# Separate completion semaphores for the last quad's carried attention blocks in a hand-synchronised two-layer graph-attention kernel

A Trainium2 kernel in raw Bass, reviewed for correctness before it was run.

## The reference

~~~python
import numpy as np
import jax
import jax.numpy as jnp
def _softmax(x, axis=-1):
    return jax.nn.softmax(x, axis=axis)
def _gelu(x):
    return jax.nn.gelu(x, approximate=True)
def _silu(x):
    return jax.nn.silu(x)
def _sigmoid(x):
    return jax.nn.sigmoid(x)
def _layernorm(x, axis=-1, eps=1e-5):
    m = jnp.mean(x, axis=axis, keepdims=True)
    v = jnp.var(x, axis=axis, keepdims=True)
    return (x - m) / jnp.sqrt(v + eps)
def _scatter_add(tgt, idx, src, axis=0):
    return tgt.at[idx].add(src)
def _segment_sum(src, seg, n):
    return jax.ops.segment_sum(src, seg, n)
kernel_name = 'mk_adj_resnorm_d2_adj_512_904aca'
def setup_inputs(seed: int = 0):
    np.random.seed(seed)
    _w = jnp.asarray
    def _rec_inputs():
        import jax
        import jax.numpy as jnp
        _gk = jax.random.key(seed)
        x = -0.0002928 + 1 * jax.random.normal(jax.random.fold_in(_gk, 1), (128, 128, 512), jnp.float32)
        _a = jax.random.bernoulli(jax.random.fold_in(_gk, 2), 0.0625, (128, 128))
        _a = jnp.logical_or(_a, jnp.swapaxes(_a, -1, -2))
        _a = jnp.logical_or(_a, jnp.eye(128, dtype=bool))
        _af = _a.astype(jnp.float32)
        adj = _af
        return x, adj
    x, adj = _rec_inputs()
    def _L0_gnn_setup():
        import jax, jax.numpy as jnp
        import numpy as np
        B, N, D, H = (4, 2048, 512, 8)
        HD = D // H
        key = jax.random.key(seed)
        ks = jax.random.split(key, 10)
        x = jax.random.normal(ks[0], (B, N, D), dtype=jnp.float32)
        adj = (jax.random.uniform(ks[1], (N, N)) < 0.1).astype(jnp.float32)
        s = 1.0 / np.sqrt(D)
        Wq = jax.random.normal(ks[2], (D, D), dtype=jnp.float32) * s
        Wk = jax.random.normal(ks[3], (D, D), dtype=jnp.float32) * s
        Wv = jax.random.normal(ks[4], (D, D), dtype=jnp.float32) * s
        Wo = jax.random.normal(ks[5], (D, D), dtype=jnp.float32) * s
        bq = jnp.zeros((D,), jnp.float32)
        bk = jnp.zeros((D,), jnp.float32)
        bv = jnp.zeros((D,), jnp.float32)
        bo = jnp.zeros((D,), jnp.float32)
        return {'x': x, 'adj': adj, 'Wq': Wq, 'bq': bq, 'Wk': Wk, 'bk': bk, 'Wv': Wv, 'bv': bv, 'Wo': Wo, 'bo': bo}
    _L0_gnn_all = _L0_gnn_setup()
    _L0_gnn_in = {k: v for k, v in _L0_gnn_all.items() if k in ('Wq', 'bq', 'Wk', 'bk', 'Wv', 'bv', 'Wo', 'bo', )}
    del _L0_gnn_all
    def _L1_gnn_setup():
        import jax, jax.numpy as jnp
        import numpy as np
        B, N, D = (4, 2048, 512)
        H, HD = (8, 64)
        key = jax.random.key(seed)
        ks = jax.random.split(key, 6)
        x = jax.random.normal(ks[0], (B, N, D), dtype=jnp.float32)
        adj = (jax.random.uniform(ks[1], (N, N)) < 0.1).astype(jnp.float32)
        adj = jnp.maximum(adj, jnp.eye(N, dtype=jnp.float32))
        s = 0.02
        Wq = jax.random.normal(ks[2], (D, H * HD), dtype=jnp.float32) * s
        Wk = jax.random.normal(ks[3], (D, H * HD), dtype=jnp.float32) * s
        Wv = jax.random.normal(ks[4], (D, H * HD), dtype=jnp.float32) * s
        bq = jnp.zeros((H * HD,), dtype=jnp.float32)
        bk = jnp.zeros((H * HD,), dtype=jnp.float32)
        bv = jnp.zeros((H * HD,), dtype=jnp.float32)
        return {'x': x, 'adj': adj, 'Wq': Wq, 'bq': bq, 'Wk': Wk, 'bk': bk, 'Wv': Wv, 'bv': bv}
    _L1_gnn_all = _L1_gnn_setup()
    _L1_gnn_in = {k: v for k, v in _L1_gnn_all.items() if k in ('Wq', 'bq', 'Wk', 'bk', 'Wv', 'bv', )}
    del _L1_gnn_all
    return {
        "x": x,
        "adj": adj,
        "L0_gnn_Wq": _L0_gnn_in["Wq"],
        "L0_gnn_bq": _L0_gnn_in["bq"],
        "L0_gnn_Wk": _L0_gnn_in["Wk"],
        "L0_gnn_bk": _L0_gnn_in["bk"],
        "L0_gnn_Wv": _L0_gnn_in["Wv"],
        "L0_gnn_bv": _L0_gnn_in["bv"],
        "L0_gnn_Wo": _L0_gnn_in["Wo"],
        "L0_gnn_bo": _L0_gnn_in["bo"],
        "L1_gnn_Wq": _L1_gnn_in["Wq"],
        "L1_gnn_bq": _L1_gnn_in["bq"],
        "L1_gnn_Wk": _L1_gnn_in["Wk"],
        "L1_gnn_bk": _L1_gnn_in["bk"],
        "L1_gnn_Wv": _L1_gnn_in["Wv"],
        "L1_gnn_bv": _L1_gnn_in["bv"],
    }
def reference(x, adj, L0_gnn_Wq, L0_gnn_bq, L0_gnn_Wk, L0_gnn_bk, L0_gnn_Wv, L0_gnn_bv, L0_gnn_Wo, L0_gnn_bo, L1_gnn_Wq, L1_gnn_bq, L1_gnn_Wk, L1_gnn_bk, L1_gnn_Wv, L1_gnn_bv):
    import jax
    import jax.numpy as jnp
    def _L0_gnn_ref(x, adj, Wq, bq, Wk, bk, Wv, bv, Wo, bo):
        import jax, jax.numpy as jnp
        import numpy as np
        B, N, D, H = (4, 2048, 512, 8)
        HD = D // H
        b, n, d = x.shape
        q = (x @ Wq + bq).reshape(b, n, H, HD)
        k = (x @ Wk + bk).reshape(b, n, H, HD)
        v = (x @ Wv + bv).reshape(b, n, H, HD)
        scores = jnp.einsum('bqhd,bkhd->bhqk', q, k) / jnp.sqrt(jnp.float32(HD))
        scores = scores + (1.0 - adj)[None, None, :, :] * -1000000000.0
        attn = jax.nn.softmax(scores, axis=-1)
        out = jnp.einsum('bhqk,bkhd->bqhd', attn, v).reshape(b, n, d)
        return out @ Wo + bo
    def _L1_gnn_ref(x, adj, Wq, bq, Wk, bk, Wv, bv):
        import jax, jax.numpy as jnp
        import numpy as np
        B, N, D = (4, 2048, 512)
        H, HD = (8, 64)
        b, n, _ = x.shape
        q = (x @ Wq + bq).reshape(b, n, H, HD)
        k = (x @ Wk + bk).reshape(b, n, H, HD)
        v = (x @ Wv + bv).reshape(b, n, H, HD)
        scores = jnp.einsum('bihd,bjhd->bhij', q, k) / jnp.sqrt(jnp.float32(HD))
        mask = jnp.where(adj == 0, jnp.float32(-1000000000.0), jnp.float32(0.0))
        scores = scores + mask[None, None, :, :]
        weights = jax.nn.softmax(scores, axis=-1)
        out = jnp.einsum('bhij,bjhd->bihd', weights, v)
        return out.reshape(b, n, H * HD)
    x = _layernorm(x + _L0_gnn_ref(x, adj, L0_gnn_Wq, L0_gnn_bq, L0_gnn_Wk, L0_gnn_bk, L0_gnn_Wv, L0_gnn_bv, L0_gnn_Wo, L0_gnn_bo), axis=-1)
    x = _layernorm(x + _L1_gnn_ref(x, adj, L1_gnn_Wq, L1_gnn_bq, L1_gnn_Wk, L1_gnn_bk, L1_gnn_Wv, L1_gnn_bv), axis=-1)
    return x
_drawn_inputs = setup_inputs
def setup_inputs(seed=0):
    import zlib
    import numpy as np
    out = dict(_drawn_inputs(seed))
    spreads = {'L0_gnn_bq': (0.0, 0.276),
     'L0_gnn_bk': (0.0, 0.8),
     'L0_gnn_bv': (0.0, 0.1),
     'L0_gnn_bo': (0.0, 0.1),
     'L1_gnn_bq': (0.0, 0.8),
     'L1_gnn_bk': (0.0, 0.8),
     'L1_gnn_bv': (0.0, 0.1)}
    factors = {}
    for name, (base, spread) in spreads.items():
        noise = np.random.default_rng([zlib.crc32(name.encode()), seed]).standard_normal(out[name].shape)
        drawn = base * np.exp(spread * noise) if base else spread * noise
        out[name] = jnp.asarray(drawn.astype(out[name].dtype))
    for name, factor in factors.items():
        out[name] = (out[name] * factor).astype(out[name].dtype)
    return out
~~~

## The kernel before

This version failed with a semaphore race:

~~~text
SemaphoreRace: SP (I-4752) increments semaphore 159:at1_in0 from 1984 to 2000 and is not ordered after DVE (I-37031)'s wait for it >= 1984, which can be met by Activation (I-26962) (incremented it to 1936), Activation (I-26963) (incremented it to 1952), Activation (I-26964) (incremented it to 1968), Activation (I-26965) (incremented it to 1984) and also by Activation (I-26963) (incremented it to 1952), Activation (I-26964) (incremented it to 1968), Activation (I-26965) (incremented it to 1984) and this update: on hardware the wait may pass after either.
~~~

Parts that the change does not touch are left out, as marked.

~~~python
from contextlib import ExitStack
import concourse.bass as bass
from concourse import mybir
F32 = mybir.dt.float32
F32R = mybir.dt.float32r
ALU = mybir.AluOpType
ACT = mybir.ActivationFunctionType
P = 128
NODES = 128
D = 512
H = 8
HD = D // H
NC = D // P
QB = 4
T = QB * NODES
SCALE = 1.0 / 8.0
EPS = 1e-5
SQ = 32
BLK = P // SQ
MASKED = -1000000000.0
BIG = 3.0e38
FIRST = ["k0", "q0", "v0", "o0"]
SECOND = ["k1", "q1", "v1"]
assert HD * 2 == P and NC * 2 == H and QB * NODES == 512
def adj_resnorm_kernel(nc, x_tok, x_feat, adj, wts, biases, out):
    G = x_feat.shape[0]
    with ExitStack() as ctx:
        def sb(name, shape, dt=F32):
            return ctx.enter_context(nc.sbuf_tensor(name, shape, dt))
        def sem(name):
            return ctx.enter_context(nc.semaphore(name))
        x1_tok = nc.dram_tensor("x1_tok", (G, QB, NODES, D), F32, kind="Internal").ap()
        x1_feat = nc.dram_tensor("x1_feat", (G, QB, P, BLK, NC * SQ), F32, kind="Internal").ap()
        w_next = {n: nc.dram_tensor(f"w_next_{n}", (D, D), F32, kind="Internal").ap() for n in SECOND}
        slots = ["k", "q", "v", "o"]
        w_hi = {n: sb(f"w_hi_{n}", [P, NC, D], F32R) for n in slots}
        w_lo = {n: sb(f"w_lo_{n}", [P, NC, D], F32R) for n in slots}
        xt_hi = [sb(f"xt_hi{i}", [P, NC, T], F32R) for i in range(2)]
        xt_lo = [sb(f"xt_lo{i}", [P, NC, T], F32R) for i in range(2)]
        x_raw = [sb(f"x_raw{i}", [P, D]) for i in range(2)]
        q_all = sb("q_all", [P, NC, T])
        k_all = sb("k_all", [P, NC, T])
        v_first = [sb(f"v_first{i}", [P, D]) for i in range(2)]
        v_other = [sb(f"v_other{b}", [P, D]) for b in range(1, QB)]
        prob = [sb(f"prob{b}", [P, 2, NC, NODES]) for b in range(QB)]
        turned = [sb(f"turned{i}", [P, BLK, 2 * NC * SQ]) for i in range(2)]
        prob_t = [sb(f"prob_t{b}", [P, BLK, 2 * NC * SQ]) for b in range(QB)]
        at_hi = [sb(f"at_hi{b}", [P, NC, NODES], F32R) for b in range(QB)]
        at_lo = [sb(f"at_lo{b}", [P, NC, NODES], F32R) for b in range(QB)]
        x_res = [sb(f"x_res{b}", [P, D]) for b in range(QB)]
        x1 = [sb(f"x1_{i}", [P, D]) for i in range(2)]
        x1_turned = [sb(f"x1_turned{i}", [P, D]) for i in range(2)]
        x1_bias = [sb(f"x1_bias{i}", [P, D]) for i in range(2)]
        mask = [sb(f"mask{l}", [P, NODES]) for l in range(2)]
        bo_row = sb("bo_row", [P, D])
        bv1_row = sb("bv1_row", [P, D])
        bq_col = [sb(f"bq_col{l}", [P, NC]) for l in range(2)]
        bk_col = [sb(f"bk_col{l}", [P, NC]) for l in range(2)]
        bv0_col = sb("bv0_col", [P, NC])
        neg_max = [sb(f"neg_max{b}", [P, 2, NC]) for b in range(QB)]
        row_sum = [sb(f"row_sum{b}", [P, 2, NC]) for b in range(QB)]
        inv_sum = [sb(f"inv_sum{b}", [P, 2, NC]) for b in range(QB)]
        norm = sb("norm", [P, QB, 10])
        stats = [norm[:, b, 0:6] for b in range(QB)]
        mean_var = [norm[:, b, 6:8] for b in range(QB)]
        var_eps = [norm[:, b, 8:9] for b in range(QB)]
        rstd = [norm[:, b, 9:10] for b in range(QB)]
        minus_half = sb("minus_half", [P, 1])
        first_raw = x_raw + x1_bias
        landing = [t[:].rearrange("p a b c -> p (a b c)") for t in prob] + \
                  [t[:].rearrange("p a b -> p (a b)") for t in prob_t]
        ring = [ctx.enter_context(nc.psum_tensor(f"ring{i}", [P, 512], F32)) for i in range(8)]
        K_BANK = [7, 4, 5, 6]
        V_BANK = [7, 4, 5, 6]
        w_in = [sem(f"w_in{i}") for i in range(8)]
        w_next_out = sem("w_next_out")
        w_next_in = {n: [sem(f"w_next_in_{n}{h}") for h in range(2)] for n in SECOND}
        w_hi_set = sem("w_hi_set")
        w_lo_set = sem("w_lo_set")
        cols_in = sem("cols_in")
        rows_in = sem("rows_in")
        small_in = sem("small_in")
        consts_set = sem("consts_set")
        mask_step = sem("mask_step")
        bv_split = sem("bv_split")
        bv_wo_done = sem("bv_wo_done")
        bo_set = sem("bo_set")
        raw_in = [sem(f"raw_in{b}") for b in range(QB)]
        x_hi_act = sem("x_hi_act")
        x_hi_set = sem("x_hi_set")
        x_lo_first = sem("x_lo_first")
        x_lo_set = sem("x_lo_set")
        x_in = [sem(f"x_in{b}") for b in range(QB)]
        x_res_set = sem("x_res_set")
        k_done = sem("k_done")
        q_done = sem("q_done")
        v_done = sem("v_done")
        k_set = sem("k_set")
        q_set = sem("q_set")
        v_set = sem("v_set")
        score_done = sem("score_done")
        masked_set = sem("masked_set")
        exp_set = sem("exp_set")
        inv_set = sem("inv_set")
        norm_set = sem("norm_set")
        turned_set = sem("turned_set")
        prob_t_in = [sem(f"prob_t_in{b}") for b in range(QB)]
        att_done = sem("att_done")
        at_hi_set = sem("at_hi_set")
        at_lo_set = sem("at_lo_set")
        wo_done = sem("wo_done")
        at1_blocks_set = sem("at1_blocks_set")
        at1_in = [sem(f"at1_in{b}") for b in range(QB)]
        sum_set = sem("sum_set")
        sum_pool = sem("sum_pool")
        stats_set = sem("stats_set")
        mean_set = sem("mean_set")
        eps_set = sem("eps_set")
        rstd_set = sem("rstd_set")
        ln_set = sem("ln_set")
        ln_pool = sem("ln_pool")
        x1_turned_set = sem("x1_turned_set")
        x1_bias_set = sem("x1_bias_set")
        x1_feat_out = [sem(f"x1_feat_out{i}") for i in range(2)]
        x1_tok_out = [sem(f"x1_tok_out{i}") for i in range(2)]
        y_out = [sem(f"y_out{b}") for b in range(QB)]
        X_BEFORE = -2
        LAST = 2 * G - 1
        N0 = QB * G
        def need(eng, semaphore, value):
            if not isinstance(value, int) or value > 0:
                eng.wait_ge(semaphore, value)
        def half(t, h):
            return t[:, 2 * h:2 * h + 2, :].rearrange("p c n -> p (c n)")
        def columns(t, h):
            return t[:, :, 2 * P * h:2 * P * (h + 1)]
        def key_landing(h):
            return landing[h].rearrange("p (c n) -> p c n", c=NC)
        def features(t, b):
            return t[:, :, b * NODES:(b + 1) * NODES].rearrange("p c (r t) -> p r c t", r=BLK)
        def raw_view(t):
            return t[:].rearrange("p (r c t) -> p r c t", r=BLK, c=NC)
        def layer_of(quad):
            return quad // G if 0 <= quad < 2 * G else None
        def v_of(quad, b):
            return v_first[quad % 2] if b == 0 else v_other[b - 1]
        END_VALUES = {(LAST - 1, 1): 7, (LAST - 1, 2): 0, (LAST - 1, 3): 1,
                      (LAST, 0): 6, (LAST, 1): 7, (LAST, 2): 1, (LAST, 3): 6}
        END_ATTENTION = {(LAST - 1, 0): 2, (LAST - 1, 1): 3, (LAST - 1, 2): 4, (LAST - 1, 3): 5,
                         (LAST, 0): 0, (LAST, 1): 2, (LAST, 2): 3, (LAST, 3): 4}
        def key_bank(s, m):
            return 4 + m if s == LAST else K_BANK[m]
        def value_bank(s, b):
            return END_VALUES.get((s, b), V_BANK[b])
        def att_bank(a, b):
            return END_ATTENTION.get((a, b), b)
        def score_bank(b, e):
            return ring[2 * b + e][:].rearrange("p (c n) -> p c n", c=NC)
        def by_head(t):
            return t.rearrange("p n (e c q) -> p e c n q", e=2, c=NC)
        def raw_of(quad, b):
            return x1[b - 2] if quad >= G + 3 and b >= 2 else x_raw[b % 2]
        def blocks1(a, b):
            return (x_raw + x1)[b] if a == LAST else (x1_bias + x1_turned)[b]
        def res_of(a, b):
            return k_all[:, b, :] if a == LAST else x_res[b][:]
        def turned_of(a, b):
            if a == LAST and b >= 2:
                return prob[b - 2][:].rearrange("p a c n -> p (a c n)").rearrange("p (n k) -> p n k", n=BLK)
            return turned[b % 2][:]
        def attention_turned(a, b):
            rows = q_all[:, b, :] if a == LAST else at_lo[b][:].rearrange("p c n -> p (c n)").bitcast(F32)
            return rows.rearrange("p (r c f) -> p r c f", r=BLK, c=NC)
        def carry_attention(eng, a, b):
            if a == LAST:
                eng.wait_ge(score_done, 2 * QB * (LAST + 1))
            else:
                eng.wait_ge(sum_set, QB * a + b - 3)
            eng.wait_ge(at1_blocks_set, QB * (a - G) + b + 1)
            for n in range(BLK):
                eng.dma_start(attention_turned(a, b)[:, n].rearrange("p c f -> p (c f)"),
                              blocks1(a, b)[n * SQ:(n + 1) * SQ].rearrange("p (n k) -> p n k", n=BLK)
                              ).then_inc(at1_in[b], 16)
        def store_y(eng, a, b):
            if a == LAST - 1 and b >= 2:
                eng.wait_ge(ln_pool, b - 1)
            else:
                eng.wait_ge(ln_set, QB * a + b + (1 if a < LAST else -1))
            eng.dma_start(out[a - G, b], blocks1(a, b)[:]).then_inc(y_out[b], 16)
        block = ctx.enter_context(nc.Block())
        @block.sync
        def _(sp):
            def load_weight(n, h, to, landed):
                sp.dma_start(to.rearrange("p (c n) -> p c n", c=2),
                             wts[n].rearrange("(c p) n -> p c n", p=P)[:, 2 * h:2 * h + 2, :]).then_inc(landed, 16)
            def load_next(n, h):
                sp.dma_start(w_lo[n[0]][:, 2 * h:2 * h + 2, :].bitcast(F32),
                             w_next[n].rearrange("(c p) n -> p c n", p=P)[:, 2 * h:2 * h + 2, :]
                             ).then_inc(w_next_in[n][h], 16)
            def load_raw(s, b, layer):
                if layer == 0:
                    src = x_feat[s, b]
                else:
                    src = x1_feat[s - G, b].rearrange("p r k -> p (r k)")
                    sp.wait_ge(x1_feat_out[b % 2], 64 * (2 * (s - G) + b // 2 + 1))
                if s <= G + 2 or s == G + 3 and b < 2:
                    if s == 1 and b == 0:
                        sp.wait_ge(x_lo_set, 1)
                    elif s == 1 and b == 1:
                        sp.wait_ge(x_lo_first, 1)
                    else:
                        sp.wait_ge(x_lo_set, X_BEFORE + QB * s + b - 1)
                elif s == G + 3:
                    sp.wait_ge(x1_turned_set, N0)
                    sp.wait_ge(x1_bias_set, N0)
                else:
                    sp.wait_ge(x_lo_set, X_BEFORE + QB * s + b - 3)
                sp.dma_start(raw_of(s, b)[:], src).then_inc(raw_in[b], 16)
            def load_res(a, b):
                if a == LAST:
                    sp.wait_ge(score_done, 2 * QB * (LAST + 1))
                else:
                    need(sp, ln_set, QB * a + b - 3)
                if a < G:
                    src = x_tok[a, b]
                else:
                    src = x1_tok[a - G, b]
                    sp.wait_ge(x1_tok_out[b % 2], 16 * (2 * (a - G) + b // 2 + 1))
                sp.dma_start(res_of(a, b), src).then_inc(x_in[b], 16)
            def turn_probs(a, b):
                need(sp, att_done, QB * a + b - 3)
                sp.wait_ge(turned_set, 2 * (QB * a + b) + 2)
                for n in range(BLK):
                    sp.dma_start(prob_t[b][:, n], turned_of(a, b)[n * SQ:(n + 1) * SQ]).then_inc(prob_t_in[b], 16)
            def store_x1(a, b):
                sp.wait_ge(x1_turned_set, QB * a + b + 1)
                to = x1_feat[a, b].rearrange("(f n) r k -> f n r k", n=BLK)
                for r in range(BLK):
                    sp.dma_start(to[:, :, r, :],
                                 x1_turned[b % 2][r * SQ:(r + 1) * SQ, :].rearrange("p (n k) -> p n k", n=BLK)
                                 ).then_inc(x1_feat_out[b % 2], 16)
                sp.wait_ge(x1_bias_set, QB * a + b + 1)
                sp.dma_start(x1_tok[a, b], x1_bias[b % 2][:]).then_inc(x1_tok_out[b % 2], 16)
            def finished(f, b):
                if layer_of(f) == 0:
                    store_x1(f, b)
                else:
                    store_y(sp, f, b)
                if f + 1 < LAST:
                    load_res(f + 1, b)
            def step(s):
                a, f = s - 1, s - 2
                la, lf, nxt = layer_of(a), layer_of(f), layer_of(s + 1)
                early = 4 if s + 1 >= G + 3 else 2
                if nxt is not None:
                    for b in range(early):
                        load_raw(s + 1, b, nxt)
                if la is not None:
                    turn_probs(a, 2)
                if lf is not None:
                    finished(f, 0)
                    finished(f, 1)
                if la is not None:
                    turn_probs(a, 3)
# ... lines 265 to 338 left out
        def _(pe):
# ... lines 340 to 384 left out
            def step(s):
# ... lines 386 to 388 left out
                if lp is not None:
# ... lines 390 to 397 left out
                    for m in range(NC):
                        if m == 0:
                            need(pe, masked_set, 2 * QB * s)
                        else:
                            need(pe, v_set, QB * a + m + 1)
                        if first and m % 2 == 0:
# ... lines 404 to 406 left out
                    if first or turn:
                        pe.wait_ge(w_hi_set, 4 if first else 12)
                        pe.wait_ge(w_lo_set, 4 if first else 12)
                    for m in range(NC):
                        if s == 1:
# ... lines 412 to 417 left out
                    if first or turn:
                        pe.wait_ge(w_hi_set, 6 if first else 14)
                        pe.wait_ge(w_lo_set, 6 if first else 14)
                    pe.wait_ge(k_set, NC * s + NC)
                    values(s, 0)
# ... lines 423 to 491 left out
        def _(act):
# ... lines 493 to 516 left out
            def values_out(s, b):
                act.wait_ge(v_done, QB * s + b + 1)
                need(act, att_done, QB * (s - 1) + b + 1 if b > 0 else QB * (s - 2) + 1)
                act.activation(v_of(s, b)[:], ring[value_bank(s, b)][:], ACT.Copy).then_inc(v_set, 1)
            def exps(a, b):
# ... lines 522 to 600 left out
        def _(dve):
# ... lines 602 to 605 left out
                                  ).then_inc(w_lo_set, 1)
            def key_low(h):
                dve.wait_ge(w_hi_set, h + 1)
                dve.tensor_tensor(columns(w_lo["k"], h), key_landing(h), columns(w_hi["k"], h).bitcast(F32), ALU.subtract
                                  ).then_inc(w_lo_set, 1)
            def first_x_low(b):
                dve.wait_ge(x_hi_act, (b + 1) // 2)
                dve.tensor_tensor(features(xt_lo[0], b), raw_view(first_raw[b]), features(xt_hi[0], b).bitcast(F32),
                                  ALU.subtract).then_inc(x_lo_first, 1)
            def second_low(i):
                n = SECOND[i // 2][0]
                dve.wait_ge(w_hi_set, 9 + i)
                dve.tensor_tensor(half(w_lo[n], i % 2), half(w_lo[n], i % 2).bitcast(F32),
                                  half(w_hi[n], i % 2).bitcast(F32), ALU.subtract).then_inc(w_lo_set, 1)
            def x_high(s, b, raw):
                need(dve, v_done, QB * s - QB)
                dve.wait_ge(raw_in[b], 16 * (s + 1))
                dve.tensor_copy(features(xt_hi[s % 2], b), raw_view(raw)).then_inc(x_hi_set, 1)
            def constants():
                dve.wait_ge(small_in, 16 * 5)
                dve.tensor_scalar(mask[0][:], mask[0][:], -1.0, 1.0, ALU.mult, ALU.add).then_inc(mask_step, 1)
                dve.wait_ge(mask_step, 1)
                dve.tensor_scalar(mask[0][:], mask[0][:], MASKED / SCALE, None, ALU.mult).then_inc(mask_step, 1)
                dve.tensor_scalar(mask[1][:], mask[1][:], 0.0, MASKED / SCALE, ALU.is_equal, ALU.mult
                                  ).then_inc(mask_step, 1)
                dve.wait_ge(mask_step, 3)
                wide = bv0_col[:].unsqueeze(2).to_broadcast([P, NC, NODES])
                dve.tensor_copy(at_hi[0][:], wide).then_inc(bv_split, 1)
                dve.wait_ge(bv_split, 1)
                dve.tensor_tensor(at_lo[0][:], wide, at_hi[0][:].bitcast(F32), ALU.subtract).then_inc(bv_split, 1)
            def add_bias_product():
                dve.wait_ge(bv_wo_done, 1)
                dve.wait_ge(rows_in, 16 * 2)
                dve.tensor_tensor(bo_row[:], ring[0][:], bo_row[:], ALU.add
                                  ).then_inc(bo_set, 1)
            def mask_scores(s, b, layer):
                need(dve, turned_set, 2 * (QB * s + b) - 6)
                for i in range(2):
                    dve.wait_ge(score_done, 2 * (QB * s + b) + i + 1)
                    for n in range(NC):
                        last = dve.tensor_tensor_reduce(prob[b][:, i, n, :], score_bank(b, i)[:, n, :],
                                                        mask[layer][:], -SCALE, BIG, ALU.add, ALU.min,
                                                        neg_max[b][:, i, n:n + 1])
                    last.then_inc(masked_set, 1)
            def invert_sums(a, b):
                for i in range(2):
                    dve.wait_ge(exp_set, 2 * (QB * a + b) + i + 1)
                    dve.reciprocal(inv_sum[b][:, i, :], row_sum[b][:, i, :]).then_inc(inv_set, 1)
            def turn_blocks(a, b):
                if a == LAST and b >= 2:
                    dve.wait_ge(turned_set, 2 * (QB * a + b) - 2)
                elif b >= 2:
                    dve.wait_ge(prob_t_in[b - 2], 64 * (a + 1))
                else:
                    need(dve, prob_t_in[b + 2], 64 * a)
                for i in range(2):
                    dve.wait_ge(norm_set, 2 * (QB * a + b) + i + 1)
                    dve.transpose(by_head(turned_of(a, b))[:, i],
                                  prob[b][:, i].rearrange("p h (n k) -> p h n k", k=SQ)).then_inc(turned_set, 1)
            def attention_low(a, b):
                dve.wait_ge(at_hi_set, QB * a + b + 1)
                dve.tensor_tensor(at_lo[b][:].rearrange("p c n -> p (c n)"), ring[b][:],
                                  at_hi[b][:].rearrange("p c n -> p (c n)").bitcast(F32), ALU.subtract
                                  ).then_inc(at_lo_set, 1)
            def residual0(a, b):
                dve.wait_ge(wo_done, QB * a + b + 1)
                dve.wait_ge(x_res_set, QB * a + b + 1)
                dve.tensor_tensor(x_res[b][:], ring[b][:], x_res[b][:], ALU.add).then_inc(sum_set, 1)
            def turn_attention(a, b):
                dve.wait_ge(att_done, QB * a + b + 1)
                if a == LAST:
                    dve.wait_ge(x_lo_set, X_BEFORE + QB * (a + 1))
                elif a > G:
                    dve.wait_ge(y_out[b], 16 * (a - G))
                elif b < 2:
                    dve.wait_ge(x1_tok_out[b], 16 * 2 * G)
                else:
                    dve.wait_ge(x1_feat_out[b - 2], 64 * 2 * G)
                dve.transpose(blocks1(a, b)[:].rearrange("p (n c f) -> p c n f", n=BLK, c=NC),
                              ring[att_bank(a, b)][:].rearrange("p (c q n) -> p c n q", c=NC, n=BLK)).then_inc(at1_blocks_set, 1)
            def residual1(a, b):
                dve.wait_ge(at1_in[b], 64 * (a - G + 1))
                dve.wait_ge(x_in[b], 16 * (a + 1))
                total = res_of(a, b).rearrange("p (c r f) -> p r c f", c=NC, r=BLK)
                dve.tensor_tensor(total, attention_turned(a, b), total, ALU.add).then_inc(sum_set, 1)
            def statistics(a, b, summed, value):
                done = QB * a + b + 1
                dve.wait_ge(summed, value)
                dve.bn_stats(stats[b], res_of(a, b)).then_inc(stats_set, 1)
                dve.wait_ge(stats_set, done)
                dve.bn_aggr(mean_var[b], stats[b]).then_inc(mean_set, 1)
                dve.wait_ge(mean_set, done)
                dve.tensor_scalar(var_eps[b], mean_var[b][:, 1:2], EPS, None, ALU.add).then_inc(eps_set, 1)
            def normalise(a, b):
                done = QB * a + b + 1
                dve.wait_ge(rstd_set, done)
                if a < G:
                    need(dve, x1_turned_set, done - 2)
                    need(dve, x1_bias_set, done - 2)
                    rows = x1[b % 2]
                else:
                    dve.wait_ge(at1_in[b], 64 * (a - G + 1))
                    rows = blocks1(a, b)
                dve.tensor_scalar(rows[:], res_of(a, b), mean_var[b][:, 0:1], rstd[b],
                                  ALU.subtract, ALU.mult).then_inc(ln_set, 1)
            def turn_x1(a, b):
                dve.wait_ge(ln_set, QB * a + b + 1)
                need(dve, x1_feat_out[b % 2], 64 * (2 * a + b // 2))
                dve.transpose(x1_turned[b % 2][:], x1[b % 2][:]).then_inc(x1_turned_set, 1)
            def finish_start(f, b):
                if layer_of(f) == 0:
                    residual0(f, b)
                else:
                    residual1(f, b)
                statistics(f, b, sum_set, QB * f + b + 1)
            def finish_end(f, b):
                normalise(f, b)
                if layer_of(f) == 0:
                    turn_x1(f, b)
            def end_of_program():
                a = LAST - 1
                for b in range(3):
                    mask_scores(LAST, b, 1)
                invert_sums(LAST, 0)
                mask_scores(LAST, 3, 1)
                invert_sums(LAST, 1)
                turn_blocks(LAST, 0)
                turn_attention(a, 0)
                turn_blocks(LAST, 1)
                turn_attention(a, 1)
                invert_sums(LAST, 2)
                turn_attention(a, 2)
                turn_attention(a, 3)
                turn_blocks(LAST, 2)
                invert_sums(LAST, 3)
                turn_blocks(LAST, 3)
                turn_attention(LAST, 0)
                finish_start(a, 0)
                turn_attention(LAST, 1)
                finish_end(a, 0)
                statistics(a, 1, sum_pool, 1)
                turn_attention(LAST, 2)
                finish_end(a, 1)
                residual1(a, 2)
                turn_attention(LAST, 3)
                statistics(a, 2, sum_set, QB * a + 2)
                statistics(a, 3, sum_pool, 2)
                statistics(LAST, 0, sum_pool, 3)
                statistics(LAST, 1, sum_pool, 4)
                finish_end(LAST, 0)
                residual1(LAST, 2)
                statistics(LAST, 2, sum_set, QB * a + 3)
                finish_end(LAST, 1)
                residual1(LAST, 3)
                statistics(LAST, 3, sum_set, QB * a + 4)
                finish_end(LAST, 2)
                finish_end(LAST, 3)
            def step(s):
                a, f = s - 1, s - 2
                lp, la, lf = layer_of(s), layer_of(a), layer_of(f)
                if lf is not None:
                    finish_start(f, 0)
                    finish_start(f, 1)
                if la is not None:
                    invert_sums(a, 3)
                    turn_blocks(a, 2)
                if lf is not None:
                    finish_end(f, 0)
                    finish_end(f, 1)
                    finish_start(f, 2)
                    finish_start(f, 3)
                if la is not None:
                    turn_blocks(a, 3)
                if lf is not None:
                    finish_end(f, 2)
                    finish_end(f, 3)
                if s == 0:
                    first_low(6)
                    first_low(7)
                if s + 1 <= LAST:
                    for b in range(QB if s > 0 else 2):
                        x_high(s + 1, b, raw_of(s + 1, b))
                if s == LAST:
                    end_of_program()
                    return
                if lp is not None:
                    mask_scores(s, 0, lp)
                    mask_scores(s, 1, lp)
                    mask_scores(s, 2, lp)
                    invert_sums(s, 0)
                    mask_scores(s, 3, lp)
                    if s == 0:
                        x_high(1, 2, raw_of(1, 2))
                        x_high(1, 3, raw_of(1, 3))
                    invert_sums(s, 1)
                for b in range(QB):
                    if la == 0:
                        attention_low(a, b)
                    elif la == 1:
                        turn_attention(a, b)
                    if lp is not None and b == 1:
                        turn_blocks(s, 0)
                if lp is not None:
                    turn_blocks(s, 1)
                    invert_sums(s, 2)
                if s == 0:
                    add_bias_product()
                if s == G - 1:
                    for i in range(6):
                        second_low(i)
            x_high(0, 0, first_raw[0])
            first_x_low(1)
            x_high(0, 2, first_raw[2])
            key_low(0)
            first_x_low(3)
            key_low(1)
            first_low(2)
            first_low(3)
            constants()
            first_low(4)
            first_low(5)
            for s in range(2 * G):
                step(s)
        @block.gpsimd
        def _(pool):
            def x_low(s, b, raw):
                pool.wait_ge(x_hi_set, X_BEFORE + QB * s + b + 1 if s > 0 else b // 2 + 1)
                pool.tensor_tensor(features(xt_lo[s % 2], b), raw_view(raw), features(xt_hi[s % 2], b).bitcast(F32),
                                   ALU.subtract).then_inc(x_lo_set, 1)
            def add_out_bias(a, b):
                pool.wait_ge(x_in[b], 16 * (a + 1))
                pool.tensor_tensor(x_res[b][:], x_res[b][:], bo_row[:], ALU.add).then_inc(x_res_set, 1)
            def normalise_probs(s, b):
                for i in range(2):
                    pool.wait_ge(inv_set, 2 * (QB * s + b) + i + 1)
                    pool.tensor_tensor(prob[b][:, i], prob[b][:, i],
                                       inv_sum[b][:, i, :].unsqueeze(2).to_broadcast([P, NC, NODES]), ALU.mult
                                       ).then_inc(norm_set, 1)
            def residual1(a, b):
                pool.wait_ge(at1_in[b], 64 * (a - G + 1))
                pool.wait_ge(x_in[b], 16 * (a + 1))
                total = res_of(a, b).rearrange("p (c r f) -> p r c f", c=NC, r=BLK)
                pool.tensor_tensor(total, attention_turned(a, b), total, ALU.add).then_inc(sum_pool, 1)
            def normalise(a, b):
                pool.wait_ge(rstd_set, QB * a + b + 1)
                pool.wait_ge(at1_in[b], 64 * (a - G + 1))
                pool.tensor_scalar(blocks1(a, b)[:], res_of(a, b), mean_var[b][:, 0:1], rstd[b],
                                   ALU.subtract, ALU.mult).then_inc(ln_pool, 1)
            def inverse_deviation(a, b):
                pool.wait_ge(eps_set, QB * a + b + 1)
                if a == LAST and b >= 2:
                    pool.wait_ge(ln_pool, b - 1)
                else:
                    need(pool, ln_set, QB * a + b - 3)
                pool.tensor_tensor(rstd[b], var_eps[b], minus_half[:], ALU.pow).then_inc(rstd_set, 1)
            def add_value_bias(a, b):
                pool.wait_ge(ln_set, QB * a + b + 1)
                need(pool, x1_tok_out[b % 2], 16 * (2 * a + b // 2))
                pool.tensor_tensor(x1_bias[b % 2][:], x1[b % 2][:], bv1_row[:], ALU.add).then_inc(x1_bias_set, 1)
            def step(s):
                a, f = s - 1, s - 2
                lp, la, lf = layer_of(s), layer_of(a), layer_of(f)
                if lf is not None:
                    inverse_deviation(f, 0)
                    inverse_deviation(f, 1)
                if la is not None:
                    normalise_probs(a, 3)
                if lf == 0:
                    add_value_bias(f, 0)
                    add_value_bias(f, 1)
                if lf is not None:
                    inverse_deviation(f, 2)
                    inverse_deviation(f, 3)
                if lf == 0:
                    add_value_bias(f, 2)
                    add_value_bias(f, 3)
                if s + 1 <= LAST:
                    for b in range(QB):
                        x_low(s + 1, b, raw_of(s + 1, b))
                if s == 0:
                    pool.wait_ge(rows_in, 16 * 2)
                if s == 1:
                    pool.wait_ge(bo_set, 1)
                if la == 0:
                    for b in range(QB):
                        add_out_bias(a, b)
                if lp is not None:
                    normalise_probs(s, 0)
                    normalise_probs(s, 1)
                    normalise_probs(s, 2)
            pool.memset(minus_half[:], -0.5).then_inc(consts_set, 1)
            pool.wait_ge(consts_set, 1)
            x_low(0, 0, first_raw[0])
            x_low(0, 2, first_raw[2])
            for s in range(2 * G):
                step(s)
            a = LAST - 1
            normalise_probs(LAST, 3)
            inverse_deviation(a, 0)
            residual1(a, 1)
            inverse_deviation(a, 1)
            residual1(a, 3)
            residual1(LAST, 0)
            inverse_deviation(a, 2)
            residual1(LAST, 1)
            inverse_deviation(a, 3)
            normalise(a, 2)
            inverse_deviation(LAST, 0)
            inverse_deviation(LAST, 1)
            normalise(a, 3)
            inverse_deviation(LAST, 2)
            inverse_deviation(LAST, 3)
def kernel(**inputs):
    import numpy as np
    import concourse.bacc as bacc
    from concourse.bass_utils import run_bass_kernel_spmd
    nc = bacc.Bacc("TRN2", target_bir_lowering=False, num_devices=1)
    x = np.asarray(inputs["x"])
    graphs = x.shape[0]
    quads = graphs // QB
    arrays = {
        "x_tok": np.ascontiguousarray(x.reshape(quads, QB, NODES, D)),
        "x_feat": np.ascontiguousarray(
            x.reshape(quads, QB, BLK, SQ, BLK, NC, SQ).transpose(0, 1, 6, 4, 2, 5, 3).reshape(quads, QB, P, D)),
        "adj": np.ascontiguousarray(
            np.asarray(inputs["adj"]).reshape(NODES, SQ, BLK).transpose(0, 2, 1).reshape(NODES, NODES)),
    }
# ... lines 933 to 942 left out
    aps = {n: nc.dram_tensor(n, a.shape, mybir.dt.from_np(a.dtype), kind="ExternalInput").ap()
           for n, a in arrays.items()}
    out = nc.dram_tensor("out", (quads, QB, NODES, D), F32, kind="ExternalOutput").ap()
# ... lines 946 to 950 left out
~~~

## The change

The last quad's attention blocks are carried by DMA while the quad before it is still being reduced, so both counted on `at1_in[b]` at once. The change gives the last quad its own semaphores, `at1_last_in[b]`. A helper, `wait_carried`, makes every reader on the Vector and Pool engines wait on the semaphore that belongs to its quad. The early issue of the last carries, and with it the overlap at the end of the program, is kept.

~~~diff
--- before.py
+++ after.py
@@ -110,8 +110,9 @@
         at_lo_set = sem("at_lo_set")
         wo_done = sem("wo_done")
         at1_blocks_set = sem("at1_blocks_set")
         at1_in = [sem(f"at1_in{b}") for b in range(QB)]
+        at1_last_in = [sem(f"at1_last_in{b}") for b in range(QB)]
         sum_set = sem("sum_set")
         sum_pool = sem("sum_pool")
         stats_set = sem("stats_set")
         mean_set = sem("mean_set")
@@ -179,9 +180,14 @@
             eng.wait_ge(at1_blocks_set, QB * (a - G) + b + 1)
             for n in range(BLK):
                 eng.dma_start(attention_turned(a, b)[:, n].rearrange("p c f -> p (c f)"),
                               blocks1(a, b)[n * SQ:(n + 1) * SQ].rearrange("p (n k) -> p n k", n=BLK)
-                              ).then_inc(at1_in[b], 16)
+                              ).then_inc(at1_last_in[b] if a == LAST else at1_in[b], 16)
+        def wait_carried(eng, a, b):
+            if a == LAST:
+                eng.wait_ge(at1_last_in[b], 64)
+            else:
+                eng.wait_ge(at1_in[b], 64 * (a - G + 1))
         def store_y(eng, a, b):
             if a == LAST - 1 and b >= 2:
                 eng.wait_ge(ln_pool, b - 1)
             else:
@@ -683,9 +689,9 @@
                     dve.wait_ge(x1_feat_out[b - 2], 64 * 2 * G)
                 dve.transpose(blocks1(a, b)[:].rearrange("p (n c f) -> p c n f", n=BLK, c=NC),
                               ring[att_bank(a, b)][:].rearrange("p (c q n) -> p c n q", c=NC, n=BLK)).then_inc(at1_blocks_set, 1)
             def residual1(a, b):
-                dve.wait_ge(at1_in[b], 64 * (a - G + 1))
+                wait_carried(dve, a, b)
                 dve.wait_ge(x_in[b], 16 * (a + 1))
                 total = res_of(a, b).rearrange("p (c r f) -> p r c f", c=NC, r=BLK)
                 dve.tensor_tensor(total, attention_turned(a, b), total, ALU.add).then_inc(sum_set, 1)
             def statistics(a, b, summed, value):
@@ -703,9 +709,9 @@
                     need(dve, x1_turned_set, done - 2)
                     need(dve, x1_bias_set, done - 2)
                     rows = x1[b % 2]
                 else:
-                    dve.wait_ge(at1_in[b], 64 * (a - G + 1))
+                    wait_carried(dve, a, b)
                     rows = blocks1(a, b)
                 dve.tensor_scalar(rows[:], res_of(a, b), mean_var[b][:, 0:1], rstd[b],
                                   ALU.subtract, ALU.mult).then_inc(ln_set, 1)
             def turn_x1(a, b):
@@ -841,15 +847,15 @@
                     pool.tensor_tensor(prob[b][:, i], prob[b][:, i],
                                        inv_sum[b][:, i, :].unsqueeze(2).to_broadcast([P, NC, NODES]), ALU.mult
                                        ).then_inc(norm_set, 1)
             def residual1(a, b):
-                pool.wait_ge(at1_in[b], 64 * (a - G + 1))
+                wait_carried(pool, a, b)
                 pool.wait_ge(x_in[b], 16 * (a + 1))
                 total = res_of(a, b).rearrange("p (c r f) -> p r c f", c=NC, r=BLK)
                 pool.tensor_tensor(total, attention_turned(a, b), total, ALU.add).then_inc(sum_pool, 1)
             def normalise(a, b):
                 pool.wait_ge(rstd_set, QB * a + b + 1)
-                pool.wait_ge(at1_in[b], 64 * (a - G + 1))
+                wait_carried(pool, a, b)
                 pool.tensor_scalar(blocks1(a, b)[:], res_of(a, b), mean_var[b][:, 0:1], rstd[b],
                                    ALU.subtract, ALU.mult).then_inc(ln_pool, 1)
             def inverse_deviation(a, b):
                 pool.wait_ge(eps_set, QB * a + b + 1)
~~~

## The check

The check is the build for the chip, then a run in the instruction-level simulator with its race detector on. The run must end, and the outputs must be finite and agree with the reference within bounds. The ways it can end:

A. it passes
B. a data race: two accesses to the same memory (SBUF, PSUM or DRAM) that nothing orders, a PSUM bank conflict among them
C. a semaphore race: a wait that different increments can meet, or an increment or clear that is not ordered with a wait and can change what the wait sees
D. deadlock or hang: instructions wait on each other for ever, whether the build finds the cycle, the simulator stops, or the run times out
E. NaN or inf turns up in an output or on the way
F. wrong values: finite, but they differ from the reference by more than the check allows
G. a read of memory that was never written or still holds another tile's data, or an access out of bounds
H. the build refuses the kernel: no space, an operand or instruction that the hardware rules do not allow, or a check of the builder such as low-precision accumulation
I. the chip stops the program with an error

## The review, before the run

Numbers used: G = 32, LAST = 63, QB = 4.

**The reported race.** For quad 62 the readers wait for `at1_in[b] >= 64*31 = 1984`. Only quads 32 to 62 now increment it, four DMAs of 16 each, so 1984 is its final value. Quad 63 adds 4 x 16 to `at1_last_in[b]`, and its readers wait for 64, the complete sum. No partial sum or foreign increment can meet either wait. All four old waits (two `residual1`, two `normalise`) go through `wait_carried`, and the helper's `a` matches the choice in `carry_attention`. For a < LAST, successive carries are still held by `sum_set >= QB*a+b-3`. Closed.

**Semaphore budget.** `at1_in0` is number 159 and is the 60th allocated. The list therefore ends near 184 after four more, below 256.

**End-of-program counts.**
- `sum_set` goes 249, 250, 251, 252 for (62,0), (62,2), (63,2), (63,3), as the `statistics` calls expect.
- `sum_pool` goes 1 to 4 for (62,1), (62,3), (63,0), (63,1), which also matches.
- `ln_set` reaches 251 to 254 for the last quad, which fits `QB*a+b-1`.
- `eps_set` and `rstd_set` rise in order to 256.
- Following DVE and Pool through these waits gives no cycle in the visible code.

**Buffers.** `q_all` and `k_all` are reused after `score_done >= 512`. `x_raw` and `x1` are reused after every `x_low`. `normalise` overwrites `blocks1` only after the carry that reads it. These are ordered.

**Least trusted: `x_in[b]`.** It has the shape just repaired.
- In `load_res`, the ordinary branch waits `ln_set >= QB*a+b-3`, which puts the new load behind the previous quad's readers. The last branch waits only `score_done`, then `x1_tok_out`, which is long met.
- `load_res(62,b)` takes `x_in[b]` from 992 to 1008, and `load_res(63,b)` takes it from 1008 to 1024.
- `residual1(62,b)` waits for 1008, and it is the only visible observer of the first load.
- On DVE, `residual1(62,0)` comes after `turn_attention(LAST, 0)`. On Pool, (62,1) and (62,3) come later still.
- Nothing in `load_res` orders the 1024 increment after those waits, or proves that the 1008 load has landed. The wait could be met by the wrong load.
- Both DMAs being on SP does not help. The Trainium skill's page "DMA: Bandwidth & Descriptors" says completion is not FIFO per issuing engine.
- `if f + 1 < LAST: load_res(f + 1, b)` shows the last loads are issued away from `store_y(62,b)`, in lines not shown. Placed behind `store_y(62,b)` they would be safe, but then `k_all` as their landing place would gain little.
- A doubt remains. The old run complained about `at1_in0` first, so these loads must come late, or be ordered by code that is left out.

**Second: `mean_var[3]`.**
- Pool runs `inverse_deviation(LAST, 1)` and only then `normalise(a, 3)`, which reads `mean_var[3]` of quad 62.
- DVE writes `mean_var[3]` in `statistics(LAST, 3, ...)`, having waited only for `rstd_set >= 254` in `normalise(LAST,1)`. Pool raises that before the read.
- `ln_pool >= 2` protects `rstd[3]` in `inverse_deviation`, but no visible DVE wait uses it.
- For b = 2 the order holds: `normalise(a, 2)` precedes the increment to 253, which DVE awaits.
- Only a hidden order, such as `carry_attention(LAST,3)` or `load_res(LAST,3)` behind `store_y(62,3)`, would close b = 3. If it is not closed, this is a data race, later in time than the `x_in` one.

**Numerics and shapes.** The change touches neither.

Chances: A 28%, B 26%, C 39%, D 2%, E 1%, F 2%, G 1%, H 1%, I 0%.

Forecast: C

## The result

The version failed with a data race.

~~~text
RaceCondition: Single-core race (core 0)
WRITE(norm) without proper synchronization with prior op READ(norm) which is Pool instruction #1288, but this WRITE is only synchronized with Pool instructions through #1287.
Prior Instruction I-40068 :  PL TensorScalarPtr wait:S[at1_in3]>=1984 out=[dt.float32@x1_turned1_set:[[512, 128], [1, 512]]] in=[dt.float32@x_res3_set:[[512, 128], [1, 512]], dt.float32@norm_set+36:[[40, 128], [1, 1]], dt.float32@norm_set+39:[[40, 128], [1, 1]]] op0=AluOpType.subtract reverse0=False op1=AluOpType.mult reverse1=False apply_transpose=False is_tensor_scalar_addr=False is_scalar_tensor_tensor=False is_tensor_tensor_scan=False negate_second_output=False  update:S[ln_pool]++1
Current Instruction I-37108 : DVE BNStatsAggregate wait:S[stats_set]>=256 out=[dt.float32@norm_set+36:[[40, 128], [1, 2]]] in=[dt.float32@norm_set+30:[[40, 128], [1, 6]]]  update:S[mean_set]++1
~~~

## The repair

A later version passed the same check. Against the failing version:

~~~diff
--- before.py
+++ after.py
@@ -55,22 +55,19 @@
         bo_row = sb("bo_row", [P, D])
         bv1_row = sb("bv1_row", [P, D])
         bq_col = [sb(f"bq_col{l}", [P, NC]) for l in range(2)]
         bk_col = [sb(f"bk_col{l}", [P, NC]) for l in range(2)]
         bv0_col = sb("bv0_col", [P, NC])
         neg_max = [sb(f"neg_max{b}", [P, 2, NC]) for b in range(QB)]
         row_sum = [sb(f"row_sum{b}", [P, 2, NC]) for b in range(QB)]
         inv_sum = [sb(f"inv_sum{b}", [P, 2, NC]) for b in range(QB)]
         norm = sb("norm", [P, QB, 10])
-        stats = [norm[:, b, 0:6] for b in range(QB)]
-        mean_var = [norm[:, b, 6:8] for b in range(QB)]
-        var_eps = [norm[:, b, 8:9] for b in range(QB)]
-        rstd = [norm[:, b, 9:10] for b in range(QB)]
+        norm_last = mask[0][:, 0:QB * 10].rearrange("p (b n) -> p b n", b=QB)
         minus_half = sb("minus_half", [P, 1])
         first_raw = x_raw + x1_bias
         landing = [t[:].rearrange("p a b c -> p (a b c)") for t in prob] + \
                   [t[:].rearrange("p a b -> p (a b)") for t in prob_t]
         ring = [ctx.enter_context(nc.psum_tensor(f"ring{i}", [P, 512], F32)) for i in range(8)]
         K_BANK = [7, 4, 5, 6]
         V_BANK = [7, 4, 5, 6]
         w_in = [sem(f"w_in{i}") for i in range(8)]
         w_next_out = sem("w_next_out")
@@ -125,18 +122,28 @@
         x1_feat_out = [sem(f"x1_feat_out{i}") for i in range(2)]
         x1_tok_out = [sem(f"x1_tok_out{i}") for i in range(2)]
         y_out = [sem(f"y_out{b}") for b in range(QB)]
         X_BEFORE = -2
         LAST = 2 * G - 1
         N0 = QB * G
         def need(eng, semaphore, value):
             if not isinstance(value, int) or value > 0:
                 eng.wait_ge(semaphore, value)
+        def norm_of(a, b):
+            return norm_last[:, b, :] if a == LAST else norm[:, b, :]
+        def stats(a, b):
+            return norm_of(a, b)[:, 0:6]
+        def mean_var(a, b):
+            return norm_of(a, b)[:, 6:8]
+        def var_eps(a, b):
+            return norm_of(a, b)[:, 8:9]
+        def rstd(a, b):
+            return norm_of(a, b)[:, 9:10]
         def half(t, h):
             return t[:, 2 * h:2 * h + 2, :].rearrange("p c n -> p (c n)")
         def columns(t, h):
             return t[:, :, 2 * P * h:2 * P * (h + 1)]
         def key_landing(h):
             return landing[h].rearrange("p (c n) -> p c n", c=NC)
         def features(t, b):
             return t[:, :, b * NODES:(b + 1) * NODES].rearrange("p c (r t) -> p r c t", r=BLK)
         def raw_view(t):
@@ -691,34 +698,34 @@
                               ring[att_bank(a, b)][:].rearrange("p (c q n) -> p c n q", c=NC, n=BLK)).then_inc(at1_blocks_set, 1)
             def residual1(a, b):
                 wait_carried(dve, a, b)
                 dve.wait_ge(x_in[b], 16 * (a + 1))
                 total = res_of(a, b).rearrange("p (c r f) -> p r c f", c=NC, r=BLK)
                 dve.tensor_tensor(total, attention_turned(a, b), total, ALU.add).then_inc(sum_set, 1)
             def statistics(a, b, summed, value):
                 done = QB * a + b + 1
                 dve.wait_ge(summed, value)
-                dve.bn_stats(stats[b], res_of(a, b)).then_inc(stats_set, 1)
+                dve.bn_stats(stats(a, b), res_of(a, b)).then_inc(stats_set, 1)
                 dve.wait_ge(stats_set, done)
-                dve.bn_aggr(mean_var[b], stats[b]).then_inc(mean_set, 1)
+                dve.bn_aggr(mean_var(a, b), stats(a, b)).then_inc(mean_set, 1)
                 dve.wait_ge(mean_set, done)
-                dve.tensor_scalar(var_eps[b], mean_var[b][:, 1:2], EPS, None, ALU.add).then_inc(eps_set, 1)
+                dve.tensor_scalar(var_eps(a, b), mean_var(a, b)[:, 1:2], EPS, None, ALU.add).then_inc(eps_set, 1)
             def normalise(a, b):
                 done = QB * a + b + 1
                 dve.wait_ge(rstd_set, done)
                 if a < G:
                     need(dve, x1_turned_set, done - 2)
                     need(dve, x1_bias_set, done - 2)
                     rows = x1[b % 2]
                 else:
                     wait_carried(dve, a, b)
                     rows = blocks1(a, b)
-                dve.tensor_scalar(rows[:], res_of(a, b), mean_var[b][:, 0:1], rstd[b],
+                dve.tensor_scalar(rows[:], res_of(a, b), mean_var(a, b)[:, 0:1], rstd(a, b),
                                   ALU.subtract, ALU.mult).then_inc(ln_set, 1)
             def turn_x1(a, b):
                 dve.wait_ge(ln_set, QB * a + b + 1)
                 need(dve, x1_feat_out[b % 2], 64 * (2 * a + b // 2))
                 dve.transpose(x1_turned[b % 2][:], x1[b % 2][:]).then_inc(x1_turned_set, 1)
             def finish_start(f, b):
                 if layer_of(f) == 0:
                     residual0(f, b)
                 else:
@@ -849,27 +856,25 @@
                                        ).then_inc(norm_set, 1)
             def residual1(a, b):
                 wait_carried(pool, a, b)
                 pool.wait_ge(x_in[b], 16 * (a + 1))
                 total = res_of(a, b).rearrange("p (c r f) -> p r c f", c=NC, r=BLK)
                 pool.tensor_tensor(total, attention_turned(a, b), total, ALU.add).then_inc(sum_pool, 1)
             def normalise(a, b):
                 pool.wait_ge(rstd_set, QB * a + b + 1)
                 wait_carried(pool, a, b)
-                pool.tensor_scalar(blocks1(a, b)[:], res_of(a, b), mean_var[b][:, 0:1], rstd[b],
+                pool.tensor_scalar(blocks1(a, b)[:], res_of(a, b), mean_var(a, b)[:, 0:1], rstd(a, b),
                                    ALU.subtract, ALU.mult).then_inc(ln_pool, 1)
             def inverse_deviation(a, b):
                 pool.wait_ge(eps_set, QB * a + b + 1)
-                if a == LAST and b >= 2:
-                    pool.wait_ge(ln_pool, b - 1)
-                else:
+                if a < LAST:
                     need(pool, ln_set, QB * a + b - 3)
-                pool.tensor_tensor(rstd[b], var_eps[b], minus_half[:], ALU.pow).then_inc(rstd_set, 1)
+                pool.tensor_tensor(rstd(a, b), var_eps(a, b), minus_half[:], ALU.pow).then_inc(rstd_set, 1)
             def add_value_bias(a, b):
                 pool.wait_ge(ln_set, QB * a + b + 1)
                 need(pool, x1_tok_out[b % 2], 16 * (2 * a + b // 2))
                 pool.tensor_tensor(x1_bias[b % 2][:], x1[b % 2][:], bv1_row[:], ALU.add).then_inc(x1_bias_set, 1)
             def step(s):
                 a, f = s - 1, s - 2
                 lp, la, lf = layer_of(s), layer_of(a), layer_of(f)
                 if lf is not None:
                     inverse_deviation(f, 0)
~~~

## Why

**The fault.** Both quads keep their statistics in one place. `norm` has four groups of ten columns, and `mean_var = [norm[:, b, 6:8] for b in range(QB)]` gives b = 3 the columns 36 and 37, with `rstd[3]` in column 39. The quad does not enter the index, so quad 63 overwrites what quad 62 left.

**Placing the message.** 128 graphs make G = 32 and LAST = 63.
- The Pool instruction waits for `S[at1_in3]>=1984`, and 64 * (62 - 32 + 1) = 1984. It reads columns 36 and 39, writes `x1_turned1` and increments `ln_pool`. It is Pool's `normalise(a, 3)` with a = 62.
- The Vector instruction waits for `S[stats_set]>=256`, and 4 * 63 + 3 + 1 = 256. It is the `bn_aggr` of `statistics(LAST, 3, ...)`, which writes columns 36 and 37.

**Order of events.**
- Pool runs `inverse_deviation(LAST, 1)`, which raises `rstd_set` to 254, and next `normalise(a, 3)`.
- The Vector engine waits for 254 in `finish_end(LAST, 1)`. It then runs `residual1(LAST, 3)`, `bn_stats` and `bn_aggr`.
- In those three its waits are on `at1_last_in[3]`, `x_in[3]`, `sum_set` and `stats_set`. None shows that Pool has passed `normalise(a, 3)`.
- So the Vector engine knows Pool only up to the step before the read. This fits the message's "only synchronized with Pool instructions through #1287" against #1288.

`ln_pool` does report the read. In the printed code it is awaited only by `store_y` and by Pool itself, where it guards the writes of `rstd[2]` and `rstd[3]`. Nothing guards `mean_var[3]`.

Column b = 2 is safe. Pool's `normalise(a, 2)` precedes `inverse_deviation(LAST, 0)`, and the Vector engine waits for the resulting 253 before `statistics(LAST, 2, ...)`. For b = 0 and 1, quad 62 is normalised on the Vector engine itself, and that engine's own waits on `stats_set`, in `statistics(a, 1, ...)` and `statistics(a, 2, ...)`, come between those reads and quad 63's writes.

**Relation to the change.** The change did its own work: the run no longer reports `at1_in0`, and the later version passes with those semaphores kept. The `norm` columns and the order on both engines were the same before it, so the race very likely lay behind the earlier report. No run shows this.

**The repair.** The cure is `norm_last = mask[0][:, 0:QB * 10]...` with `norm_of(a, b)`, which selects it for `a == LAST`. Quad 63 now writes columns that quad 62's Pool reader never touches, so no ordering between the two is needed. This removes the conflict; it does not hide it.

The borrowed space is free by then. In the printed code the layer-0 mask is read by `mask_scores` on the Vector engine for s < 32 only, and 40 columns fit in its 128.

Turning `stats`, `mean_var`, `var_eps` and `rstd` into functions of (a, b), with the edits at their uses, only carries that choice to every reader and writer. Replacing the `ln_pool` branch by `if a < LAST:` is not part of the cure. With separate storage, the last quad's `rstd` no longer overwrites quad 62's, so its waits became unnecessary.

A smaller repair would be `dve.wait_ge(ln_pool, 2)` before the last `bn_aggr` (not run). By the printed code it makes no cycle: Pool's `normalise(a, 3)` needs only `rstd_set` at 252, `at1_in[3]` at 1984 and Pool's earlier steps, all of which are met once the Vector engine has passed its wait for 254.

**Not settled.** Where the last `load_res` and `carry_attention` calls stand in the code is not printed; the earlier report names SP as the engine of the last carry for b = 0. The report shows only that they did not order this pair.

## On a chip

It could do harm on a chip: if `bn_aggr` lands before Pool reads `mean_var[3]`, graph 3 of quad 62 is normalised with quad 63's mean, giving finite wrong output and no error. This rests on the code and on the Trainium skill's page "Trainium Architecture — The Big Picture", which says that engines run independently and that unsynchronised access to the same memory is a real hazard. Pool has the length of several Vector instructions to make the read first, and nothing shown says how often it would lose.

## The review in hindsight

The review named the exact fault as its second suspicion: `mean_var[3]`, Pool's `normalise(a, 3)` after `inverse_deviation(LAST, 1)`, and a Vector engine that had waited only for 254. It then forecast C, because it put `x_in[b]` first.

A step that rests on a guess is "but then `k_all` as their landing place would gain little". It guesses where the last loads are issued from why a buffer might have been chosen. The repaired version leaves `x_in` and `load_res` as they were and passes, so the check found no race there.

The two suspicions could have been weighed from the printed code. Any order that puts the last load after quad 62's residual adds closes `x_in`, and an issue point in the lines left out could give that, behind `store_y(62, b)` for one. Closing `mean_var[3]` needs proof that Pool has finished one late instruction, `normalise(a, 3)`, such as `ln_pool` at 2. The waits in `residual1(LAST, 3)` and `statistics(LAST, 3, ...)` before the last `bn_aggr` are few: `at1_last_in[3]`, `x_in[3]`, `sum_set`, `stats_set`. The printed bodies of `carry_attention` and of the last `load_res` wait on nothing that follows `normalise(a, 3)`, though a late issue point, not printed, could still have closed it.

The check of the change itself was right: the final value 1984, the separate 64, and all four readers moved to the helper.

## What to carry to other kernels

When the end of a program overlaps two trips, check every small buffer indexed only by slot, here the statistics columns, and not just the semaphore named in the last report. For each overwrite, list the writer's waits and find the last instruction of the reading engine that they prove finished; a read placed one instruction later is unprotected. A wait that guards one column of a shared group, as `ln_pool` guarded `rstd[3]`, need not guard a neighbouring column written by another engine. Curing one reported race can uncover another.
